# A change to a kernel

A Trainium2 kernel in raw Bass for eight cores. Each change is traced through the code before it is run; then its result is given, and at the end why.

## The reference

~~~python
import numpy as np
import jax
import jax.numpy as jnp
def _softmax(x, axis=-1):
    return jax.nn.softmax(x, axis=axis)
def _gelu(x):
    return jax.nn.gelu(x, approximate=True)
def _silu(x):
    return jax.nn.silu(x)
def _sigmoid(x):
    return jax.nn.sigmoid(x)
def _layernorm(x, axis=-1, eps=1e-5):
    m = jnp.mean(x, axis=axis, keepdims=True)
    v = jnp.var(x, axis=axis, keepdims=True)
    return (x - m) / jnp.sqrt(v + eps)
def _scatter_add(tgt, idx, src, axis=0):
    return tgt.at[idx].add(src)
def _segment_sum(src, seg, n):
    return jax.ops.segment_sum(src, seg, n)
kernel_name = 'mk_macaron_d1_jaxref_1024_ad44dd'
def setup_inputs(seed: int = 0):
    np.random.seed(seed)
    _w = jnp.asarray
    def _L0_attn_setup():
        import jax, jax.numpy as jnp
        import numpy as np
        EMBED_DIM = 1024
        NUM_HEADS = 16
        D_K = EMBED_DIM // NUM_HEADS
        MAX_LEN = 1024
        BATCH = 4
        SEQ = 1024
        key = jax.random.key(seed)
        ks = jax.random.split(key, 6)
        s = 1.0 / np.sqrt(EMBED_DIM)
        return {'x': jax.random.normal(ks[0], (BATCH, SEQ, EMBED_DIM), jnp.float32), 'Wq': jax.random.normal(ks[1], (EMBED_DIM, EMBED_DIM), jnp.float32) * s, 'bq': jnp.zeros((EMBED_DIM,), jnp.float32), 'Wk': jax.random.normal(ks[2], (EMBED_DIM, EMBED_DIM), jnp.float32) * s, 'bk': jnp.zeros((EMBED_DIM,), jnp.float32), 'Wv': jax.random.normal(ks[3], (EMBED_DIM, EMBED_DIM), jnp.float32) * s, 'bv': jnp.zeros((EMBED_DIM,), jnp.float32), 'Wo': jax.random.normal(ks[4], (EMBED_DIM, EMBED_DIM), jnp.float32) * s, 'bo': jnp.zeros((EMBED_DIM,), jnp.float32), 'rel_table': jax.random.normal(ks[5], (2 * MAX_LEN - 1, D_K), jnp.float32)}
    _L0_attn_in = _L0_attn_setup()
    def _L0_ffn_setup():
        import jax, jax.numpy as jnp
        import numpy as np
        DM = 1024
        NEXPERTS = 32
        EXPERTSETS = 4
        EXPERTSIZE = 32
        BATCH, SEQ = (4, 2048)
        key = jax.random.key(seed)
        k0, k1, k2, k3 = jax.random.split(key, 4)
        scale = 0.02
        x = jax.random.normal(k0, (BATCH, SEQ, DM), jnp.float32)
        controller = jax.random.normal(k1, (DM, NEXPERTS, EXPERTSETS), jnp.float32) * scale
        f1 = jax.random.normal(k2, (DM, NEXPERTS, EXPERTSETS, EXPERTSIZE), jnp.float32) * scale
        bias = jnp.zeros((NEXPERTS, EXPERTSETS, EXPERTSIZE), jnp.float32)
        f2 = jax.random.normal(k3, (NEXPERTS, EXPERTSETS, EXPERTSIZE, DM), jnp.float32) * scale
        return {'x': x, 'controller': controller, 'f1': f1, 'bias': bias, 'f2': f2}
    _L0_ffn_in = _L0_ffn_setup()
    _d = {
        "L0_attn_x": _L0_attn_in["x"],
        "L0_attn_Wq": _L0_attn_in["Wq"],
        "L0_attn_bq": _L0_attn_in["bq"],
        "L0_attn_Wk": _L0_attn_in["Wk"],
        "L0_attn_bk": _L0_attn_in["bk"],
        "L0_attn_Wv": _L0_attn_in["Wv"],
        "L0_attn_bv": _L0_attn_in["bv"],
        "L0_attn_Wo": _L0_attn_in["Wo"],
        "L0_attn_bo": _L0_attn_in["bo"],
        "L0_attn_rel_table": _L0_attn_in["rel_table"],
        "L0_ffn_controller": _L0_ffn_in["controller"],
        "L0_ffn_f1": _L0_ffn_in["f1"],
        "L0_ffn_bias": _L0_ffn_in["bias"],
        "L0_ffn_f2": _L0_ffn_in["f2"],
    }
    _x0 = _d["L0_attn_x"]
    _d["L0_attn_x"] = jax.random.normal(jax.random.fold_in(jax.random.key(seed), 1), (8, 2048, 1024), dtype=_x0.dtype)
    del _x0
    return _d
def reference(L0_attn_x, L0_attn_Wq, L0_attn_bq, L0_attn_Wk, L0_attn_bk, L0_attn_Wv, L0_attn_bv, L0_attn_Wo, L0_attn_bo, L0_attn_rel_table, L0_ffn_controller, L0_ffn_f1, L0_ffn_bias, L0_ffn_f2):
    def _L0_attn_ref(x, Wq, bq, Wk, bk, Wv, bv, Wo, bo, rel_table):
        import jax, jax.numpy as jnp
        import numpy as np
        EMBED_DIM = 1024
        NUM_HEADS = 16
        D_K = EMBED_DIM // NUM_HEADS
        MAX_LEN = 1024
        BATCH = 4
        SEQ = 1024
        b, n, e = x.shape
        h, d = (NUM_HEADS, D_K)
        def proj(W, bias):
            y = jnp.einsum('bne,fe->bnf', x, W) + bias
            return y.reshape(b, n, h, d).transpose(0, 2, 1, 3)
        Q = proj(Wq, bq)
        K = proj(Wk, bk)
        V = proj(Wv, bv)
        scores_content = jnp.einsum('bhid,bhjd->bhij', Q, K)
        pos = jnp.arange(n)
        rel_pos = jnp.clip(pos[:, None] - pos[None, :] + MAX_LEN - 1, 0, 2 * MAX_LEN - 2)
        rel_emb = rel_table[rel_pos]
        scores_pos = jnp.einsum('bhid,ijd->bhij', Q, rel_emb)
        scores = (scores_content + scores_pos) / np.sqrt(d).astype(np.float32)
        attn = jax.nn.softmax(scores, axis=-1)
        out = jnp.einsum('bhij,bhjd->bhid', attn, V)
        out = out.transpose(0, 2, 1, 3).reshape(b, n, e)
        return jnp.einsum('bne,fe->bnf', out, Wo) + bo
    def _L0_ffn_ref(x, controller, f1, bias, f2):
        import jax, jax.numpy as jnp
        import numpy as np
        DM = 1024
        NEXPERTS = 32
        EXPERTSETS = 4
        EXPERTSIZE = 32
        BATCH, SEQ = (4, 2048)
        B, L, d = x.shape
        t = controller.shape[1]
        g = L // t
        grouped = x.reshape(B, g, t, d)
        logits = jnp.einsum('bgtd,des->bgtes', grouped, controller)
        tie = jnp.linspace(0.0, 1e-06, t, dtype=logits.dtype).reshape(t, 1, 1)
        logits = logits + tie
        perm = (logits == jnp.max(logits, axis=-3, keepdims=True)).astype(x.dtype)
        perm = jax.lax.stop_gradient(perm)
        dispatched = jnp.einsum('bgtd,bgtes->bgesd', grouped, perm)
        inner = jax.nn.relu(jnp.einsum('bgesd,desf->bgesf', dispatched, f1) + bias)
        intermediate = jnp.einsum('bgesf,esfd->bgesd', inner, f2)
        out = jnp.einsum('bgesd,bgtes->bgtd', intermediate, perm)
        return out.reshape(B, L, d)
    x = L0_attn_x
    x = x + 0.5 * _L0_ffn_ref(_layernorm(x, axis=-1), L0_ffn_controller, L0_ffn_f1, L0_ffn_bias, L0_ffn_f2)
    x = x + _L0_attn_ref(_layernorm(x, axis=-1), L0_attn_Wq, L0_attn_bq, L0_attn_Wk, L0_attn_bk, L0_attn_Wv, L0_attn_bv, L0_attn_Wo, L0_attn_bo, L0_attn_rel_table)
    x = x + 0.5 * _L0_ffn_ref(_layernorm(x, axis=-1), L0_ffn_controller, L0_ffn_f1, L0_ffn_bias, L0_ffn_f2)
    return x
~~~

## The kernel

This version passes the check below. Parts that the changes do not touch are left out, as marked.

~~~python
import numpy as np
from contextlib import ExitStack
import concourse.bass as bass
import concourse.mybir as mybir
from concourse.bass_utils import run_bass_kernel_spmd
from concourse.ap import AP
F32 = mybir.dt.float32
AF = mybir.ActivationFunctionType
ALU = mybir.AluOpType
AX = mybir.AxisListType
S = 2048
DM = 1024
NPAIR = 8
NT = 16
NES = 128
TG = 32
FF = 32
NG = 64
QW = 2175
SCRW = 52736
class Bld:
    ENGS = ("sync", "gpsimd", "tensor", "vector", "scalar")
# ... lines 23 to 27 left out
        self.cnt = {}
    def sem(self, name):
        self.sems[name] = self.stack.enter_context(self.nc.semaphore(name))
        self.cnt[name] = 0
    def wait(self, eng, semname, val):
        if val is None or val <= 0:
            return
        s = self.sems[semname]
        self.th[eng].append(lambda e, s=s, v=val: e.wait_ge(s, v))
    def op(self, eng, fn, inc=None, n=1):
        if inc is None:
            self.th[eng].append(fn)
            return None
        self.cnt[inc] += n
        s = self.sems[inc]
        self.th[eng].append(lambda e, fn=fn, s=s, n=n: fn(e).then_inc(s, n))
        return self.cnt[inc]
    def dma(self, eng, out, in_, inc):
        return self.op(eng, lambda e, o=out, i=in_: e.dma_start(out=o, in_=i),
                       inc=inc, n=16)
def build_nc():
    nc = bass.Bass("TRN2", target_bir_lowering=False)
    x = nc.dram_tensor("x", [S, DM], F32, kind="ExternalInput").ap()
    wqt = nc.dram_tensor("wqt", [DM, DM], F32, kind="ExternalInput").ap()
    wkt = nc.dram_tensor("wkt", [DM, DM], F32, kind="ExternalInput").ap()
    wvt = nc.dram_tensor("wvt", [DM, DM], F32, kind="ExternalInput").ap()
    wot = nc.dram_tensor("wot", [DM, DM], F32, kind="ExternalInput").ap()
    bqs = nc.dram_tensor("bqs", [128, 8], F32, kind="ExternalInput").ap()
    bks = nc.dram_tensor("bks", [128, 8], F32, kind="ExternalInput").ap()
    bvrep = nc.dram_tensor("bvrep", [128, DM], F32, kind="ExternalInput").ap()
    borep = nc.dram_tensor("borep", [128, DM], F32, kind="ExternalInput").ap()
    gttd = nc.dram_tensor("gttd", [128, 2047], F32, kind="ExternalInput").ap()
    ctrlc = nc.dram_tensor("ctrlc", [128, 1024], F32, kind="ExternalInput").ap()
    f1p = nc.dram_tensor("f1p", [NES * FF, DM], F32, kind="ExternalInput").ap()
    f1bs = nc.dram_tensor("f1bs", [128, 32], F32, kind="ExternalInput").ap()
    f2r = nc.dram_tensor("f2r", [NES * FF, DM], F32, kind="ExternalInput").ap()
    identh = nc.dram_tensor("identh", [128, 128], F32, kind="ExternalInput").ap()
    maskh = nc.dram_tensor("maskh", [128, 128], F32, kind="ExternalInput").ap()
    tie4h = nc.dram_tensor("tie4h", [128, 128], F32, kind="ExternalInput").ap()
    out = nc.dram_tensor("out", [S, DM], F32, kind="ExternalOutput").ap()
    xs1 = nc.dram_tensor("xs1", [S, DM], F32).ap()
    xs2 = nc.dram_tensor("xs2", [S, DM], F32).ap()
    aofm = nc.dram_tensor("aofm", [DM, S], F32).ap()
    qsl = nc.dram_tensor("qsl", [3 * 256, QW], F32).ap()
    itb = nc.dram_tensor("itb", [NES * NG, DM], F32).ap()
    with ExitStack() as stack:
        SCR = stack.enter_context(nc.sbuf_tensor("SCR", [128, SCRW], F32))
        IDENT = stack.enter_context(nc.sbuf_tensor("IDENT", [128, 128], F32))
        TIE4 = stack.enter_context(nc.sbuf_tensor("TIE4", [128, 128], F32))
        EPS = stack.enter_context(nc.sbuf_tensor("EPS", [128, 1], F32))
        PS = stack.enter_context(nc.psum_tensor("PS", [128, 4096], F32))
        P1 = PS[:, 2560:3584]
        b = Bld(nc, stack)
        DMA_SEMS = ("ld", "sx", "so", "sp", "fba", "fbb", "fbc",
                    "fbd", "qwa", "qwb", "qwc", "gra", "grb", "grc",
                    "iwa", "iwb", "iwc", "xta", "xtb",
                    "aow", "aox", "yxa", "yxb", "yxc", "yxd",
                    "ysa", "ysb", "ysc", "ysd", "lxa", "lxb", "lxc", "lxd",
                    "rga", "rgb", "rgc", "rgd", "rha", "rhb", "rhc", "rhd",
                    "wka", "wva", "wqa")
        for s_ in DMA_SEMS + ("gm", "pe", "ac", "ve"):
            b.sem(s_)
        def barrier(eng):
            for s_ in DMA_SEMS + ("gm", "pe", "ac", "ve"):
                b.wait(eng, s_, b.cnt[s_])
        def scr(lo, hi, p0=0, p1=128):
            return SCR[p0:p1, lo:hi]
        BVR = 5120
        BQ = 7168
        BK = 7176
        STT = 7184
        XA = 7296
        HBASE = XA + 16384
        TAIL = HBASE + 16384
# ... lines 102 to 107 left out
        consts_gp = b.cnt["gm"]
        def ap(off, dims, p0=0, np_=128):
            return AP(SCR[:, :].tensor, p0 * SCRW + off, [[SCRW, np_]] + dims)
        def pap(off, dims, p0=0, np_=128):
            return AP(PS[:, :].tensor, PS[:, :].offset + p0 * 4096 + off,
                      [[4096, np_]] + dims)
        def wt(eng, *toks):
            for t in toks:
                if t is not None:
                    b.wait(eng, t[0], t[1])
        SEM = {"tensor": "pe", "scalar": "ac", "vector": "ve", "gpsimd": "gm"}
        def do(eng, fn, sig=True):
            if not sig:
                b.op(eng, fn)
                return None
            return (SEM[eng], b.op(eng, fn, inc=SEM[eng]))
        def dma(eng, out, in_, sem):
            return (sem, b.dma(eng, out, in_, sem))
        def mm(out, lhsT, rhs, start, stop, sig=False, tr=False):
            if tr:
                return do("tensor", lambda e: e.matmul(
                    out, lhsT, rhs, start=start, stop=stop,
                    is_transpose=True), sig)
            return do("tensor", lambda e: e.matmul(
                out, lhsT, rhs, start=start, stop=stop), sig)
        def emit_ln(src_hbm):
            for eng in Bld.ENGS:
                barrier(eng)
            SMALL = STT + 80
            LXS = ("lxa", "lxb", "lxc", "lxd")
            lx_ld = []
            for ch in range(4):
                src_ap = AP(src_hbm.tensor, src_hbm.offset + 512 * DM * ch,
                            [[DM, 128], [128 * DM, 4], [1, DM]])
                lx_ld.append(b.dma("sync",
                                   AP(SCR[:, :].tensor, XA + 4096 * ch,
                                      [[SCRW, 128], [DM, 4], [1, DM]]),
                                   src_ap, LXS[ch]))
            vsum = 0
            for ch in range(4):
                b.wait("vector", LXS[ch], lx_ld[ch])
                vsum = b.op("vector",
                            lambda e, ch=ch: e.reduce_sum(
                                scr(STT + 4 * ch, STT + 4 * ch + 4),
                                AP(SCR[:, :].tensor, XA + 4096 * ch,
                                   [[SCRW, 128], [DM, 4], [1, DM]]),
                                axis=AX.X),
                            inc="ve")
            for t in range(NT):
                b.wait("scalar", LXS[t // 4], lx_ld[t // 4])
                b.op("scalar",
                     lambda e, t=t: e.activation(
                         SCR[:, HBASE + 1024 * t:HBASE + 1024 * (t + 1)],
                         scr(XA + 1024 * t, XA + 1024 * (t + 1)),
                         AF.Square, accum_out=scr(STT + 16 + t, STT + 17 + t)),
                     inc="ac")
            acs = b.cnt["ac"]
            b.wait("vector", "ve", vsum)
            vmean = b.op("vector",
                         lambda e: e.tensor_scalar(
                             scr(STT + 32, STT + 48), scr(STT, STT + 16),
                             1.0 / DM, None, ALU.mult),
                         inc="ve")
            b.wait("vector", "ve", vmean)
            vmsq = b.op("vector",
                        lambda e: e.tensor_tensor(
                            scr(SMALL, SMALL + 16), scr(STT + 32, STT + 48),
                            scr(STT + 32, STT + 48), ALU.mult),
                        inc="ve")
            b.wait("vector", "ac", acs)
            b.wait("vector", "ve", vmsq)
            vvar = b.op("vector",
                        lambda e: e.scalar_tensor_tensor(
                            scr(STT + 48, STT + 64), scr(STT + 16, STT + 32),
                            1.0 / DM, scr(SMALL, SMALL + 16),
                            ALU.mult, ALU.subtract),
                        inc="ve")
            b.wait("scalar", "ve", vvar)
            b.wait("scalar", "gm", consts_gp)
            a1 = b.op("scalar",
                      lambda e: e.activation(scr(SMALL, SMALL + 16),
                                             scr(STT + 48, STT + 64),
                                             AF.Ln, bias=EPS[:, 0:1], scale=1.0),
                      inc="ac")
            b.wait("scalar", "ac", a1)
            a2 = b.op("scalar",
                      lambda e: e.activation(scr(STT + 64, STT + 80),
                                             scr(SMALL, SMALL + 16),
                                             AF.Exp, scale=-0.5),
                      inc="ac")
            b.wait("vector", "ac", a2)
            for t in range(NT):
                ht = b.op("vector",
                          lambda e, t=t: e.tensor_scalar(
                              scr(XA + 1024 * t, XA + 1024 * (t + 1)),
                              scr(XA + 1024 * t, XA + 1024 * (t + 1)),
                              scr(STT + 32 + t, STT + 33 + t),
                              scr(STT + 64 + t, STT + 65 + t),
                              ALU.subtract, ALU.mult),
                          inc="ve")
                b.wait("tensor", "ve", ht)
                b.wait("tensor", "ve", b.cnt["ve"])
                for m in range(8):
                    b.op("tensor",
                         lambda e, t=t, m=m: e.matmul(
                             P1[:, 128 * m:128 * (m + 1)],
                             scr(XA + 1024 * t + 128 * m,
                                 XA + 1024 * t + 128 * (m + 1)),
                             IDENT[:, :], start=True, stop=True,
                             is_transpose=True),
                         inc="pe")
                pev = b.cnt["pe"]
                b.wait("vector", "pe", pev)
                b.op("vector",
                     lambda e, t=t: e.tensor_copy(
                         AP(SCR[:, :].tensor, HBASE + 128 * t,
                            [[SCRW, 128], [2048, 8], [1, 128]]),
                         P1[:, 0:1024]),
                     inc="ve")
            return b.cnt["ve"]
        def emit_ffn(src_hbm, dst_hbm):
            PT, PRM, LG, BDM, BD, RM = 0, 2048, 4096, 4096, 4608, 4864
            D, H = XA, HBASE
            W1 = [TAIL + 2048 * i for i in range(4)]
            W2 = [TAIL + 2048 * i + 1024 for i in range(4)]
            ITS = (5120, TAIL + 8192, TAIL + 10240)
            CT, HFM = 5120, TAIL + 8192
            FB, MASK = TAIL + 12288, TAIL + 12320
            SUM, SQ, MEAN, VAR, RSTD, SMALL = (STT, STT + 16, STT + 32,
                                               STT + 48, STT + 64, STT + 80)
            for eng in Bld.ENGS:
                barrier(eng)
            ct_ld = dma("sync", ap(CT, [[1, 1024]]), ctrlc[:, :], "ld")
            LXS = ("lxa", "lxb", "lxc", "lxd")
            x_ld = []
# ... lines 243 to 249 left out
            WSEM = ("fba", "fbb", "fbc", "fbd")
# ... lines 251 to 265 left out
            nsing, sing_free = [0], [(), ()]
            def next_pair():
                k = npair[0] % 3
                npair[0] += 1
                return k
            def next_single():
                k = nsing[0] % 2
                nsing[0] += 1
                return k
# ... lines 275 to 287 left out
            def emit_h(ch):
                def st(base):
                    return scr(base + 4 * ch, base + 4 * ch + 4)
                wt("vector", sum_t[ch])
# ... lines 292 to 421 left out
            ITSEM = ("iwa", "iwb", "iwc")
# ... lines 423 to 456 left out
            def emit_f2(c):
                its = ITS[c % 3]
                wt("tensor", bd_t[c][1], bd_t[c][3])
                evs = []
                for nb in range(2):
                    k = next_pair()
                    wt("tensor", pair_free[k])
                    for half in range(2):
                        tok = mm(PS[:, 1024 * k + 512 * half:
                                    1024 * k + 512 * (half + 1)],
                                 ap(BD + 128 * (c % 2), [[1, 128]],
                                    64 * half, 64),
                                 ap(W2[c % 4] + 512 * nb, [[1, 512]],
                                    64 * half, 64),
                                 True, True, sig=(half == 1))
                    eng = "vector" if nb == 0 else "scalar"
                    wt(eng, tok, it_st.get(c - 3))
                    dst = ap(its + 512 * nb, [[1024, 2], [1, 512]])
                    src = PS[:, 1024 * k:1024 * (k + 1)]
                    if nb == 0:
                        ev = do("vector", lambda e, dst=dst, src=src:
                                e.tensor_copy(dst, src))
                    else:
                        ev = do("scalar", lambda e, dst=dst, src=src:
                                e.activation(dst, src, AF.Copy, scale=1.0))
                    pair_free[k] = ev
                    evs.append(ev)
                bd_free[c] = tok
                w_rd[c] = tok
                load_weights(c + 4)
                wt("gpsimd", *evs)
                it_st[c] = dma(
                    "gpsimd",
                    AP(itb.tensor, 4 * c * NG * DM,
                       [[DM, 128], [128 * DM, 2], [1, DM]]),
                    ap(its, [[1024, 2], [1, 1024]]), ITSEM[c % 3])
            for eg in range(4):
                emit_bdm(eg, 0)
                emit_bdm(eg, 1)
                for t in range(NT):
                    if t + 2 < NT:
                        emit_bdm(eg, t + 2)
                    emit_dispatch(eg, t)
# ... lines 500 to 507 left out
            IT = [D + 4096 * i for i in range(4)] + [H + 4096 * i
                                                     for i in range(4)]
            ISEM = ("rga", "rgb", "rgc", "rgd", "rha", "rhb", "rhc", "rhd")
            XT = [TAIL + 1024 * i for i in range(4)]
            XSEM = ("yxa", "yxb", "yxc", "yxd")
            SSEM = ("ysa", "ysb", "ysc", "ysd")
            last_pe = w_rd[31]
            wt("sync", last_pe, it_st[29], it_st[30], it_st[31])
            wt("gpsimd", last_pe)
            i_ld, x2_ld, c_t, s_t = {}, {}, {}, {}
            def load_it(t):
                if t >= NT:
                    return
                wt("sync", c_t.get(t - 8))
                i_ld[t] = dma("sync", ap(IT[t % 8], [[1, 4096]]),
                              AP(itb.tensor, 4 * t * DM,
                                 [[NG * DM, 128], [1, 4096]]), ISEM[t % 8])
            def load_x(t):
                if t >= NT:
                    return
                wt("gpsimd", s_t.get(t - 4))
                x2_ld[t] = dma("gpsimd", ap(XT[t % 4], [[1, 1024]]),
                               src_hbm[128 * t:128 * (t + 1), :], XSEM[t % 4])
            for t in range(7):
                load_it(t)
            for t in range(3):
                load_x(t)
            for t in range(NT):
                load_it(t + 7)
                load_x(t + 3)
                k = next_pair()
                wt("tensor", i_ld[t], pair_free[k])
                for nb in range(2):
                    for a in range(4):
                        tok = mm(pap(1024 * k + 512 * nb, [[1, 512]],
                                     32 * a, 32),
                                 ap(PRM + 128 * t + 32 * a, [[1, 32]]),
                                 ap(IT[t % 8] + 1024 * a + 512 * nb,
                                    [[1, 512]]),
                                 True, True, sig=(nb == 1 and a == 3))
                c_t[t] = tok
                wt("vector", tok, x2_ld[t])
                xo = ap(XT[t % 4], [[1, 1024]])
                y = do("vector", lambda e, xo=xo, k=k: e.scalar_tensor_tensor(
                    xo, PS[:, 1024 * k:1024 * (k + 1)], 0.5, xo,
                    ALU.mult, ALU.add))
                pair_free[k] = y
                wt("gpsimd", y)
                s_t[t] = dma("gpsimd", dst_hbm[128 * t:128 * (t + 1), :],
                             ap(XT[t % 4], [[1, 1024]]), SSEM[t % 4])
        def emit_attn(src_hbm, dst_hbm, hfm_ve):
            NEG = -3.0e38
            GT, AOT, BO2 = 0, 2048, 0
            PT = (3072, 4096)
            WQ, WK, WV = 6144, 46208, 47232
            SR = (XA, XA + 4096, XA + 8192)
            QT = XA + 12288
            KT = (TAIL + 2048, XA + 14336)
            VT = (TAIL + 4096, TAIL)
            QS = (TAIL + 8192, TAIL + 9472, TAIL + 10752)
            WO = TAIL + 2048
            AOF = HBASE
            XT = SR[2]
            MX, NM, ZZ, BQS = STT, STT + 16, STT + 32, STT + 48
            RZ, RB = TAIL + 12032, TAIL + 12160
            NIT = 16 * NPAIR
            BK_Q, BK_C, BK_T, BK_PV, BK_PJ = 0, 1024, 2048, 3072, 3584
            before = [(s_, b.cnt[s_]) for s_ in ("pe", "ac", "ve", "gm")]
            wt("tensor", ("ve", hfm_ve))
            wt("scalar", ("ve", hfm_ve), ("pe", b.cnt["pe"]))
            wt("vector", ("pe", b.cnt["pe"]))
            wt("gpsimd", *before)
            wt("sync", *before)
            def load_w(src, off, p, sem):
                return dma("sync", ap(off, [[128, 8], [1, 128]]),
                           AP(src.tensor, 128 * p,
                              [[DM, 128], [128 * DM, 8], [1, 128]]), sem)
            w_k = load_w(wkt, WK, 0, "wka")
            w_v = load_w(wvt, WV, 0, "wva")
            w_q = load_w(wqt, WQ, 0, "wqa")
            bv_ld = dma("sync", ap(BVR, [[1, 1024]]), bvrep[:, :], "sx")
            gt_ld = dma("sync", ap(GT, [[1, 2047]]), gttd[:, :], "ld")
            wt("vector", bv_ld)
            bq_tok = do("vector", lambda e: e.tensor_scalar(
                scr(BQS, BQS + 8), scr(BQ, BQ + 8), 0.125, None, ALU.mult))
            wt("scalar", bq_tok)
            state = {"pj": None, "q": [None] * 4, "k": [None, None],
                     "v": [None, None], "wk": w_k, "wv": w_v, "wq": w_q}
            def proj_qk_piece(p, dst, woff, bof, scale, wtok, nb, part):
                if part == 0:
                    wt("tensor", wtok, state["pj"])
                tok = None
                for m in (2 * part, 2 * part + 1):
                    tok = mm(PS[:, BK_PJ:BK_PJ + 512],
                             ap(woff + 128 * m, [[1, 128]]),
                             ap(HBASE + 2048 * m + 512 * nb, [[1, 512]]),
                             m == 0, m == 7, sig=(m == 7))
                if part < 3:
                    return None
                wt("scalar", tok)
                state["pj"] = do("scalar", lambda e: e.activation(
                    ap(dst + 512 * nb, [[1, 512]]), PS[:, BK_PJ:BK_PJ + 512],
                    AF.Identity, bias=scr(bof + p, bof + p + 1), scale=scale))
                return tok
            def proj_v_piece(p, c):
                wt("tensor", state["wv"] if c == 0 else None, state["pj"])
                tok = None
                for m in range(8):
                    tok = mm(PS[:, BK_PJ:BK_PJ + 128],
                             ap(HBASE + 2048 * m + 128 * c, [[1, 128]]),
                             ap(WV + 128 * m, [[1, 128]]),
                             m == 0, m == 7, sig=(m == 7))
                wt("vector", tok)
                state["pj"] = do("vector", lambda e: e.tensor_tensor(
                    ap(VT[p % 2] + 128 * c, [[1, 128]]),
                    PS[:, BK_PJ:BK_PJ + 128],
                    ap(BVR + 128 * p, [[1, 128]]), ALU.add))
                return tok
            def pieces_k(p):
                for nb in range(4):
                    for part in range(4):
                        def piece(nb=nb, part=part):
                            tok = proj_qk_piece(p, KT[p % 2], WK, BK, 1.0,
                                                state["wk"], nb, part)
                            if tok:
                                state["k"][p % 2] = state["pj"]
                            if tok and nb == 3 and p + 1 < NPAIR:
                                wt("sync", tok)
                                state["wk"] = load_w(wkt, WK, p + 1, "wka")
                        yield piece
            def pieces_v(p):
                for c in range(NT):
                    def piece(c=c):
                        tok = proj_v_piece(p, c)
                        state["v"][p % 2] = state["pj"]
                        if c == NT - 1 and p + 1 < NPAIR:
                            wt("sync", tok)
                            state["wv"] = load_w(wvt, WV, p + 1, "wva")
                    yield piece
            def pieces_q(p, nbs):
                for nb in nbs:
                    for part in range(4):
                        def piece(nb=nb, part=part):
                            tok = proj_qk_piece(p, QT, WQ, BQS, 0.125, state["wq"],
                                                nb, part)
                            if tok:
                                state["q"][nb] = state["pj"]
                            if tok and nb == 3 and p + 1 < NPAIR:
                                wt("sync", tok)
                                state["wq"] = load_w(wqt, WQ, p + 1, "wqa")
                        yield piece
            def window(q):
                if q <= 7:
                    return 0, 1151 + 128 * q, 896 - 128 * q
                return 128 * q - 896, 3071 - 128 * q, 0
# ... lines 663 to 683 left out
            QSSEM = ("qwa", "qwb", "qwc")
            def emit_qr(n, ci):
                p, q = n // 16, n % 16
                ch = qr_chunks(q)
                if ci >= len(ch):
                    return lambda: None
                o, wd, g, special = ch[ci]
                wt("tensor", state["q"][q // 4], qr_free[0], gt_ld)
                tok = None
                for h in range(2):
                    tok = mm(pap(BK_Q + 512 * h, [[1, wd]]),
                             ap(QT + 128 * q, [[1, 128]], 64 * h, 64),
                             ap(GT + g, [[1, wd]], 64 * h, 64),
                             True, True, sig=(h == 1))
                def evict():
                    slot = nqs[0] % 3
                    nqs[0] += 1
                    fill_first = special and q >= 8
                    base = QS[slot] + (128 if fill_first else 0)
                    wt("scalar", tok, qs_free[slot])
                    ev = do("scalar", lambda e: e.activation(
                        ap(base, [[640, 2], [1, wd]]),
                        pap(BK_Q, [[512, 2], [1, wd]]), AF.Copy, scale=1.0))
                    if special:
                        col = 0 if fill_first else wd - 1
                        fo = QS[slot] if fill_first else QS[slot] + wd
                        ev = do("scalar", lambda e: e.activation(
                            ap(fo, [[640, 2], [1, 128]]),
                            pap(BK_Q + col, [[512, 2], [0, 128]]),
                            AF.Copy, scale=1.0))
                    qr_free[0] = ev
                    od, wdd = o, wd
                    if special:
                        wdd = wd + 128
                        od = o - 128 if fill_first else o
                    wt("sync", ev)
                    if n >= 3 and ci == 0:
                        wt("sync", rd_tok[n - 3])
                    qs_free[slot] = dma(
                        "sync",
                        AP(qsl.tensor, (n % 3) * 256 * QW + od,
                           [[QW, 128], [128 * QW, 2], [1, wdd]]),
                        ap(QS[slot], [[640, 2], [1, wdd]]), QSSEM[slot])
                    wr_tok.setdefault(n, []).append(qs_free[slot])
                return evict
            def band(q):
                lo = max(0, 128 * (q - 8))
                hi = min(S, 128 * (q + 9))
                return lo, hi
            RDSEM = ("gra", "grb", "grc")
# ... lines 734 to 747 left out
            def sr(n, off, dims, h=None):
                if h is None:
                    return ap(SR[n % 3] + off, [[2048, 2]] + dims)
                return ap(SR[n % 3] + 2048 * h + off, dims)
# ... lines 752 to 819 left out
            def emit_rz(n):
                wt("tensor", z_tok[n], pv_free[0], rz_tok[0])
                tok = mm(PS[:, BK_PV + 128:BK_PV + 256], ap(RB, [[1, 128]]),
                         IDENT[:, :], True, True, sig=True, tr=True)
                rz_ps[0] = tok
            def evict_rz():
                wt("scalar", rz_ps[0], pv_free[0])
                rz_tok[0] = do("scalar", lambda e: e.activation(
                    ap(RZ, [[1, 128]]), PS[:, BK_PV + 128:BK_PV + 256],
                    AF.Copy, scale=1.0))
# ... lines 830 to 864 left out
            def emit_pv(n, g):
# ... lines 866 to 880 left out
                if g == 3:
# ... lines 882 to 886 left out
                    pv_free[0] = do("vector", lambda e: e.tensor_tensor(
                        ap(AOT + 512 * slot + 128 * (q % 4), [[1, 128]]),
                        PS[:, BK_PV:BK_PV + 128],
                        ap(RZ, [[1, 128]]), ALU.mult))
                    if q % 4 == 3:
                        wt("gpsimd", pv_free[0])
                        ao_tok[slot] = dma(
                            "gpsimd",
                            AP(aofm.tensor, 128 * p * S + 512 * (q // 4),
                               [[S, 128], [1, 512]]),
                            ap(AOT + 512 * slot, [[1, 512]]),
                            "aow" if slot == 0 else "aox")
                        last_ao[0] = ao_tok[slot]
            for piece in [*pieces_k(0), *pieces_q(0, range(4)), *pieces_v(0)]:
                piece()
            for n in (0, 1):
                for ci in range(4):
# ... lines 904 to 906 left out
            for n in range(NIT):
                p, q = n // 16, n % 16
                if q == 0:
                    queue = []
                    if p > 0:
                        queue += pieces_q(p, (3,))
                    if p + 1 < NPAIR:
                        queue += pieces_k(p + 1)
                        queue += pieces_v(p + 1)
                        queue += pieces_q(p + 1, range(3))
                    done = 0
# ... lines 918 to 972 left out
            XSEM = ("xta", "xtb")
            SSEM = ("so", "sp")
# ... lines 975 to 980 left out
            for t in range(NT):
# ... lines 982 to 996 left out
                y = do("vector", lambda e, xo=xo: e.tensor_tensor(
                    ap(xo, [[1, 1024]]), ap(xo, [[1, 1024]]),
                    ap(BO2, [[1, 1024]]), ALU.add))
                wt("sync", y)
                st_tok[t] = dma("sync", dst_hbm[128 * t:128 * (t + 1), :],
                                ap(xo, [[1, 1024]]), SSEM[t % 2])
                if t + 2 < NT:
                    wt("sync", st_tok[t])
                    xt_ld[t + 2] = dma("sync", ap(xo, [[1, 1024]]),
                                       src_hbm[128 * (t + 2):128 * (t + 3), :],
                                       XSEM[t % 2])
        for eng in ("vector", "scalar", "tensor", "gpsimd"):
            b.wait(eng, "ld", consts_ld)
        emit_ffn(x, xs1)
        emit_attn(xs1, xs2, emit_ln(xs1))
        emit_ffn(xs2, out)
        for s_ in ("so", "sp", "ysa", "ysb", "ysc", "ysd"):
            b.wait("sync", s_, b.cnt[s_])
        with nc.Block() as block:
            @block.sync
            def _(sync):
                for f in b.th["sync"]:
                    f(sync)
            @block.gpsimd
            def _(gpsimd):
                for f in b.th["gpsimd"]:
                    f(gpsimd)
            @block.tensor
            def _(tensor):
                for f in b.th["tensor"]:
                    f(tensor)
            @block.vector
            def _(vector):
                for f in b.th["vector"]:
                    f(vector)
            @block.scalar
            def _(scalar):
                for f in b.th["scalar"]:
                    f(scalar)
    return nc
def _host_prep(inputs):
# ... lines 1038 to 1058 left out
    g["tie4h"] = np.broadcast_to(np.tile(tie, 4), (128, 128))
# ... lines 1060 to 1070 left out
    return np.stack(outs, axis=0).astype(np.float32)
~~~

## The check

Each version is built for the chip and then run in the instruction-level simulator with its race detector on. The run must end, and the outputs must be finite and agree with the reference within bounds. A version can fail by a data race, a semaphore race, a deadlock, NaN or inf, wrong values, a read of memory that it has not written, or a refusal by the build. The simulator fills memory that was never written with NaN and refuses most reads of bytes that still belong to an earlier tile.

## Change 1, to the kernel above

~~~diff
--- before.py
+++ after.py
@@ -76,7 +76,6 @@
         TIE4 = stack.enter_context(nc.sbuf_tensor("TIE4", [128, 128], F32))
         EPS = stack.enter_context(nc.sbuf_tensor("EPS", [128, 1], F32))
         PS = stack.enter_context(nc.psum_tensor("PS", [128, 4096], F32))
-        P1 = PS[:, 2560:3584]
         b = Bld(nc, stack)
         DMA_SEMS = ("ld", "sx", "so", "sp", "fba", "fbb", "fbc",
                     "fbd", "qwa", "qwb", "qwc", "gra", "grb", "grc",
@@ -130,102 +129,36 @@
                     is_transpose=True), sig)
             return do("tensor", lambda e: e.matmul(
                 out, lhsT, rhs, start=start, stop=stop), sig)
-        def emit_ln(src_hbm):
-            for eng in Bld.ENGS:
-                barrier(eng)
-            SMALL = STT + 80
-            LXS = ("lxa", "lxb", "lxc", "lxd")
-            lx_ld = []
-            for ch in range(4):
-                src_ap = AP(src_hbm.tensor, src_hbm.offset + 512 * DM * ch,
-                            [[DM, 128], [128 * DM, 4], [1, DM]])
-                lx_ld.append(b.dma("sync",
-                                   AP(SCR[:, :].tensor, XA + 4096 * ch,
-                                      [[SCRW, 128], [DM, 4], [1, DM]]),
-                                   src_ap, LXS[ch]))
-            vsum = 0
-            for ch in range(4):
-                b.wait("vector", LXS[ch], lx_ld[ch])
-                vsum = b.op("vector",
-                            lambda e, ch=ch: e.reduce_sum(
-                                scr(STT + 4 * ch, STT + 4 * ch + 4),
-                                AP(SCR[:, :].tensor, XA + 4096 * ch,
-                                   [[SCRW, 128], [DM, 4], [1, DM]]),
-                                axis=AX.X),
-                            inc="ve")
-            for t in range(NT):
-                b.wait("scalar", LXS[t // 4], lx_ld[t // 4])
-                b.op("scalar",
-                     lambda e, t=t: e.activation(
-                         SCR[:, HBASE + 1024 * t:HBASE + 1024 * (t + 1)],
-                         scr(XA + 1024 * t, XA + 1024 * (t + 1)),
-                         AF.Square, accum_out=scr(STT + 16 + t, STT + 17 + t)),
-                     inc="ac")
-            acs = b.cnt["ac"]
-            b.wait("vector", "ve", vsum)
-            vmean = b.op("vector",
-                         lambda e: e.tensor_scalar(
-                             scr(STT + 32, STT + 48), scr(STT, STT + 16),
-                             1.0 / DM, None, ALU.mult),
-                         inc="ve")
-            b.wait("vector", "ve", vmean)
-            vmsq = b.op("vector",
-                        lambda e: e.tensor_tensor(
-                            scr(SMALL, SMALL + 16), scr(STT + 32, STT + 48),
-                            scr(STT + 32, STT + 48), ALU.mult),
-                        inc="ve")
-            b.wait("vector", "ac", acs)
-            b.wait("vector", "ve", vmsq)
-            vvar = b.op("vector",
-                        lambda e: e.scalar_tensor_tensor(
-                            scr(STT + 48, STT + 64), scr(STT + 16, STT + 32),
-                            1.0 / DM, scr(SMALL, SMALL + 16),
-                            ALU.mult, ALU.subtract),
-                        inc="ve")
-            b.wait("scalar", "ve", vvar)
-            b.wait("scalar", "gm", consts_gp)
-            a1 = b.op("scalar",
-                      lambda e: e.activation(scr(SMALL, SMALL + 16),
-                                             scr(STT + 48, STT + 64),
-                                             AF.Ln, bias=EPS[:, 0:1], scale=1.0),
-                      inc="ac")
-            b.wait("scalar", "ac", a1)
-            a2 = b.op("scalar",
-                      lambda e: e.activation(scr(STT + 64, STT + 80),
-                                             scr(SMALL, SMALL + 16),
-                                             AF.Exp, scale=-0.5),
-                      inc="ac")
-            b.wait("vector", "ac", a2)
-            for t in range(NT):
-                ht = b.op("vector",
-                          lambda e, t=t: e.tensor_scalar(
-                              scr(XA + 1024 * t, XA + 1024 * (t + 1)),
-                              scr(XA + 1024 * t, XA + 1024 * (t + 1)),
-                              scr(STT + 32 + t, STT + 33 + t),
-                              scr(STT + 64 + t, STT + 65 + t),
-                              ALU.subtract, ALU.mult),
-                          inc="ve")
-                b.wait("tensor", "ve", ht)
-                b.wait("tensor", "ve", b.cnt["ve"])
-                for m in range(8):
-                    b.op("tensor",
-                         lambda e, t=t, m=m: e.matmul(
-                             P1[:, 128 * m:128 * (m + 1)],
-                             scr(XA + 1024 * t + 128 * m,
-                                 XA + 1024 * t + 128 * (m + 1)),
-                             IDENT[:, :], start=True, stop=True,
-                             is_transpose=True),
-                         inc="pe")
-                pev = b.cnt["pe"]
-                b.wait("vector", "pe", pev)
-                b.op("vector",
-                     lambda e, t=t: e.tensor_copy(
-                         AP(SCR[:, :].tensor, HBASE + 128 * t,
-                            [[SCRW, 128], [2048, 8], [1, 128]]),
-                         P1[:, 0:1024]),
-                     inc="ve")
-            return b.cnt["ve"]
-        def emit_ffn(src_hbm, dst_hbm):
+        def emit_ln_tile(t, src, dst, ready, dst_free):
+            SUM, SQ, MEAN, VAR, RSTD, SMALL = (STT, STT + 16, STT + 32,
+                                               STT + 48, STT + 64, STT + 80)
+            def st(base):
+                return scr(base + t, base + t + 1)
+            x_ap, h_ap = ap(src, [[1, 1024]]), ap(dst, [[1, 1024]])
+            wt("scalar", ready, *dst_free)
+            sq = do("scalar", lambda e: e.activation(
+                h_ap, x_ap, AF.Square, accum_out=st(SQ)))
+            wt("vector", ready)
+            v = do("vector", lambda e: e.reduce_sum(st(SUM), x_ap, axis=AX.X))
+            wt("vector", v)
+            v = do("vector", lambda e: e.tensor_scalar(
+                st(MEAN), st(SUM), 1.0 / DM, None, ALU.mult))
+            wt("vector", v)
+            v = do("vector", lambda e: e.tensor_tensor(
+                st(SMALL), st(MEAN), st(MEAN), ALU.mult))
+            wt("vector", v, sq)
+            v = do("vector", lambda e: e.scalar_tensor_tensor(
+                st(VAR), st(SQ), 1.0 / DM, st(SMALL), ALU.mult, ALU.subtract))
+            wt("scalar", v)
+            a = do("scalar", lambda e: e.activation(
+                st(VAR), st(VAR), AF.Ln, bias=EPS[:, 0:1], scale=1.0))
+            wt("scalar", a)
+            a = do("scalar", lambda e: e.activation(
+                st(RSTD), st(VAR), AF.Exp, scale=-0.5))
+            wt("vector", a)
+            return do("vector", lambda e: e.tensor_scalar(
+                h_ap, x_ap, st(MEAN), st(RSTD), ALU.subtract, ALU.mult))
+        def emit_ffn(src_hbm):
             PT, PRM, LG, BDM, BD, RM = 0, 2048, 4096, 4096, 4608, 4864
             D, H = XA, HBASE
             W1 = [TAIL + 2048 * i for i in range(4)]
@@ -505,36 +438,38 @@
                     if cl > 0:
                         emit_f2(c - 1)
             emit_f2(31)
-            IT = [D + 4096 * i for i in range(4)] + [H + 4096 * i
-                                                     for i in range(4)]
+            return dict(last=(w_rd[31], it_st[29], it_st[30], it_st[31]),
+                        next_pair=next_pair, pair_free=pair_free)
+        def emit_combine(ffn, src_hbm, dst_hbm, IT, XT, per_tile=None):
+            PRM = 2048
+            NI, NX = len(IT), len(XT)
             ISEM = ("rga", "rgb", "rgc", "rgd", "rha", "rhb", "rhc", "rhd")
-            XT = [TAIL + 1024 * i for i in range(4)]
             XSEM = ("yxa", "yxb", "yxc", "yxd")
             SSEM = ("ysa", "ysb", "ysc", "ysd")
-            last_pe = w_rd[31]
-            wt("sync", last_pe, it_st[29], it_st[30], it_st[31])
-            wt("gpsimd", last_pe)
-            i_ld, x2_ld, c_t, s_t = {}, {}, {}, {}
+            next_pair, pair_free = ffn["next_pair"], ffn["pair_free"]
+            wt("sync", *ffn["last"])
+            wt("gpsimd", *ffn["last"])
+            i_ld, x2_ld, c_t, s_t, used = {}, {}, {}, {}, {}
             def load_it(t):
                 if t >= NT:
                     return
-                wt("sync", c_t.get(t - 8))
-                i_ld[t] = dma("sync", ap(IT[t % 8], [[1, 4096]]),
+                wt("sync", c_t.get(t - NI))
+                i_ld[t] = dma("sync", ap(IT[t % NI], [[1, 4096]]),
                               AP(itb.tensor, 4 * t * DM,
-                                 [[NG * DM, 128], [1, 4096]]), ISEM[t % 8])
+                                 [[NG * DM, 128], [1, 4096]]), ISEM[t % NI])
             def load_x(t):
                 if t >= NT:
                     return
-                wt("gpsimd", s_t.get(t - 4))
-                x2_ld[t] = dma("gpsimd", ap(XT[t % 4], [[1, 1024]]),
-                               src_hbm[128 * t:128 * (t + 1), :], XSEM[t % 4])
-            for t in range(7):
+                wt("gpsimd", s_t.get(t - NX), *used.get(t - NX, ()))
+                x2_ld[t] = dma("gpsimd", ap(XT[t % NX], [[1, 1024]]),
+                               src_hbm[128 * t:128 * (t + 1), :], XSEM[t % NX])
+            for t in range(NI - 1):
                 load_it(t)
-            for t in range(3):
+            for t in range(NX - 1):
                 load_x(t)
             for t in range(NT):
-                load_it(t + 7)
-                load_x(t + 3)
+                load_it(t + NI - 1)
+                load_x(t + NX - 1)
                 k = next_pair()
                 wt("tensor", i_ld[t], pair_free[k])
                 for nb in range(2):
@@ -542,20 +477,23 @@
                         tok = mm(pap(1024 * k + 512 * nb, [[1, 512]],
                                      32 * a, 32),
                                  ap(PRM + 128 * t + 32 * a, [[1, 32]]),
-                                 ap(IT[t % 8] + 1024 * a + 512 * nb,
+                                 ap(IT[t % NI] + 1024 * a + 512 * nb,
                                     [[1, 512]]),
                                  True, True, sig=(nb == 1 and a == 3))
                 c_t[t] = tok
                 wt("vector", tok, x2_ld[t])
-                xo = ap(XT[t % 4], [[1, 1024]])
+                xo = ap(XT[t % NX], [[1, 1024]])
                 y = do("vector", lambda e, xo=xo, k=k: e.scalar_tensor_tensor(
                     xo, PS[:, 1024 * k:1024 * (k + 1)], 0.5, xo,
                     ALU.mult, ALU.add))
                 pair_free[k] = y
                 wt("gpsimd", y)
                 s_t[t] = dma("gpsimd", dst_hbm[128 * t:128 * (t + 1), :],
-                             ap(XT[t % 4], [[1, 1024]]), SSEM[t % 4])
-        def emit_attn(src_hbm, dst_hbm, hfm_ve):
+                             ap(XT[t % NX], [[1, 1024]]), SSEM[t % NX])
+                if per_tile is not None:
+                    used[t] = per_tile(t, XT[t % NX], y)
+            return [s_t[t] for t in range(NT - NX, NT)]
+        def emit_attn(ffn, in_hbm, src_hbm, dst_hbm):
             NEG = -3.0e38
             GT, AOT, BO2 = 0, 2048, 0
             PT = (3072, 4096)
@@ -568,16 +506,13 @@
             WO = TAIL + 2048
             AOF = HBASE
             XT = SR[2]
-            MX, NM, ZZ, BQS = STT, STT + 16, STT + 32, STT + 48
+            MX, NM, ZZ, BQS = STT, STT + 16, STT + 32, STT + 96
             RZ, RB = TAIL + 12032, TAIL + 12160
             NIT = 16 * NPAIR
             BK_Q, BK_C, BK_T, BK_PV, BK_PJ = 0, 1024, 2048, 3072, 3584
-            before = [(s_, b.cnt[s_]) for s_ in ("pe", "ac", "ve", "gm")]
-            wt("tensor", ("ve", hfm_ve))
-            wt("scalar", ("ve", hfm_ve), ("pe", b.cnt["pe"]))
-            wt("vector", ("pe", b.cnt["pe"]))
-            wt("gpsimd", *before)
-            wt("sync", *before)
+            HX = (TAIL, TAIL + 1024)
+            next_pair, pair_free = ffn["next_pair"], ffn["pair_free"]
+            wt("sync", *ffn["last"])
             def load_w(src, off, p, sem):
                 return dma("sync", ap(off, [[128, 8], [1, 128]]),
                            AP(src.tensor, 128 * p,
@@ -586,16 +521,17 @@
             w_v = load_w(wvt, WV, 0, "wva")
             w_q = load_w(wqt, WQ, 0, "wqa")
             bv_ld = dma("sync", ap(BVR, [[1, 1024]]), bvrep[:, :], "sx")
-            gt_ld = dma("sync", ap(GT, [[1, 2047]]), gttd[:, :], "ld")
             wt("vector", bv_ld)
             bq_tok = do("vector", lambda e: e.tensor_scalar(
                 scr(BQS, BQS + 8), scr(BQ, BQ + 8), 0.125, None, ALU.mult))
             wt("scalar", bq_tok)
+            h_tok = {}
             state = {"pj": None, "q": [None] * 4, "k": [None, None],
                      "v": [None, None], "wk": w_k, "wv": w_v, "wq": w_q}
             def proj_qk_piece(p, dst, woff, bof, scale, wtok, nb, part):
                 if part == 0:
-                    wt("tensor", wtok, state["pj"])
+                    wt("tensor", wtok, state["pj"], h_tok[4 * nb + 2],
+                       h_tok[4 * nb + 3])
                 tok = None
                 for m in (2 * part, 2 * part + 1):
                     tok = mm(PS[:, BK_PJ:BK_PJ + 512],
@@ -610,7 +546,8 @@
                     AF.Identity, bias=scr(bof + p, bof + p + 1), scale=scale))
                 return tok
             def proj_v_piece(p, c):
-                wt("tensor", state["wv"] if c == 0 else None, state["pj"])
+                wt("tensor", state["wv"] if c == 0 else None, state["pj"],
+                   h_tok[c])
                 tok = None
                 for m in range(8):
                     tok = mm(PS[:, BK_PJ:BK_PJ + 128],
@@ -897,8 +834,47 @@
                             ap(AOT + 512 * slot, [[1, 512]]),
                             "aow" if slot == 0 else "aox")
                         last_ao[0] = ao_tok[slot]
-            for piece in [*pieces_k(0), *pieces_q(0, range(4)), *pieces_v(0)]:
+            hx_t, tr_t = {}, {}
+            todo = []
+            pk, pq, pv = (list(pieces_k(0)), list(pieces_q(0, range(4))),
+                          list(pieces_v(0)))
+            def emit_h_tr(t):
+                k = next_pair()
+                wt("tensor", hx_t[t], pair_free[k])
+                for m in range(8):
+                    tok = mm(PS[:, 1024 * k + 128 * m:1024 * k + 128 * (m + 1)],
+                             ap(HX[t % 2] + 128 * m, [[1, 128]]),
+                             IDENT[:, :], True, True, sig=(m == 7), tr=True)
+                tr_t[t] = tok
+                wt("scalar", tok)
+                h_tok[t] = do("scalar", lambda e: e.activation(
+                    ap(HBASE + 128 * t, [[2048, 8], [1, 128]]),
+                    PS[:, 1024 * k:1024 * (k + 1)], AF.Copy, scale=1.0))
+                pair_free[k] = h_tok[t]
+                if t % 4 == 3:
+                    nb = t // 4
+                    todo.extend(pk[4 * nb:4 * nb + 4] + pq[4 * nb:4 * nb + 4]
+                                + pv[4 * nb:4 * nb + 4])
+            def per_tile(t, src, y):
+                if t >= 1:
+                    emit_h_tr(t - 1)
+                hx_t[t] = emit_ln_tile(t, src, HX[t % 2], y,
+                                       (tr_t.get(t - 2),))
+                for _ in range(3):
+                    if todo:
+                        todo.pop(0)()
+                return (hx_t[t],)
+            stores = emit_combine(ffn, in_hbm, src_hbm, SR,
+                                  [TAIL + 8192 + 1024 * i for i in range(3)],
+                                  per_tile)
+            emit_h_tr(NT - 1)
+            wt("sync", ("pe", b.cnt["pe"]))
+            gt_ld = dma("sync", ap(GT, [[1, 2047]]), gttd[:, :], "ld")
+            for piece in todo:
                 piece()
+            qr_free[0], c_free[0], t_free[0] = pair_free
+            wt("scalar", *stores)
+            wt("gpsimd", ("pe", b.cnt["pe"]), ("ve", b.cnt["ve"]))
             for n in (0, 1):
                 for ci in range(4):
                     emit_qr(n, ci)()
@@ -1007,9 +983,12 @@
                                        XSEM[t % 2])
         for eng in ("vector", "scalar", "tensor", "gpsimd"):
             b.wait(eng, "ld", consts_ld)
-        emit_ffn(x, xs1)
-        emit_attn(xs1, xs2, emit_ln(xs1))
-        emit_ffn(xs2, out)
+        ffn = emit_ffn(x)
+        emit_attn(ffn, x, xs1, xs2)
+        ffn = emit_ffn(xs2)
+        emit_combine(ffn, xs2, out,
+                     [XA + 4096 * i for i in range(8)],
+                     [TAIL + 1024 * i for i in range(4)])
         for s_ in ("so", "sp", "ysa", "ysb", "ysc", "ysd"):
             b.wait("sync", s_, b.cnt[s_])
         with nc.Block() as block:
~~~

### Trace

1. The diff, in order.
 - `P1` (PSUM 2560:3584) is removed.
 - `emit_ln` goes with its opening barrier, and `emit_ln_tile` normalises one tile, with stats in STT+0..95.
 - `emit_ffn` now stops after `emit_f2(31)` and returns tokens.
 - `emit_combine` takes `IT`, `XT`, `per_tile`. Its gpsimd wait grows to all of `ffn["last"]`.
 - `emit_attn` moves BQS to STT+96, drops the `before` waits, adds `HX`, and loads `gt_ld` later.
 - `proj_qk_piece` and `proj_v_piece` gain `h_tok` waits.
 - `emit_h_tr`, `per_tile` and the `todo` schedule are new, as are the hand-over waits and the new calls at the end.

2. Addresses. XA=7296, HBASE=23680, TAIL=40064.
 - In the first combine, IT is SR: 7296..19584. XT is TAIL+8192..11264, and HX is TAIL..TAIL+2048.
 - WK is TAIL+6144..7168, WV is TAIL+7168..8192, WQ is 6144..7168 and BVR is 5120..6144.
 - KT[0] is TAIL+2048..4096, VT[0] is TAIL+4096..6144 and QT is 19584..21632.
 - The regions live together are disjoint. BQS occupies STT+96..104, beyond SMALL (STT+80..96) and below XA (STT+112). PRM at 2048..4096 is untouched by these.

3. Can the first loads overwrite live FFN data? IT lies on D, which matmuls read. WK and WV lie on W1[3] and W2[3]. WQ and BVR lie on ITS[0], and XT lies on ITS[1] and ITS[2]. The sync queue has `wt("sync", *ffn["last"])` and gpsimd has the same. `w_rd[31]` is the last FFN matmul, and the Trainium skill's TensorE page says matmuls complete in program order. `it_st[29..31]` sit on iwc, iwa, iwb, so all three ITS slots are drained and itb is fully written.

4. Combine loop, slot counts. The prologue loads IT 0,1 and XT 0,1.
 - t=0: `load_it(2)` waits `c_t.get(-1)`, which is none; slot 2 is fresh.
 - t=1: `load_it(3)` goes to slot 0 behind `c_t[0]`. `load_x(3)` waits `s_t[0]` and `used[0]=(hx_t[0],)`.
 - t=7: slot 0 is reloaded for tile 9 behind tile 6's matmul, store and LN.
 - t=13 loads tile 15; t=14 and 15 return early.
 Does `hx_t` cover the scalar Square reading XT? Its vector op waits `a`, a scalar increment later than `sq` on a FIFO queue. It does. Each load semaphore has one transfer in flight, since the previous one on it was consumed first.

5. LN tile. `y` is waited by scalar (`ready`) and by vector before `reduce_sum`. Each vector step waits the previous one, which the skill's VectorE page asks for between a statistic and its use. `wt("vector", v, sq)` precedes reading SQ, Ln waits `v`, Exp waits `a`, and the final `tensor_scalar` waits Exp. That last wait also orders the Square's junk write to `h_ap` before the vector overwrite. EPS was already needed by the FFN's own normalisation; its wait is in the barrier that opens `emit_ffn`.

6. HX reuse. Tile t takes slot t%2, and scalar waits `tr_t.get(t-2)`. At t=2, `emit_h_tr(1)` has just run and tr_t[0] was set at t=1. At t=15 it is tr_t[13]. At t=0 and 1 HX covers W1[0] and W2[0]; `y` waits a combine matmul, later than every FFN matmul. Every HX read is completed before reuse.

7. PSUM pairs. Three pairs rotate: combine 0 takes pair 0; combine 1 takes pair 1; h_tr(0) takes pair 2; combine 2 takes pair 0 behind `y` of tile 0; h_tr(1) takes pair 1 behind `y` of tile 1. Each user waits `pair_free[k]` and stores its evict token. Eight 128-column fp32 transposes fill exactly two banks, one bank per instruction. The scalar evict reads 1024 words into `[[2048,8],[1,128]]` at HBASE+128t, the layout the projections read.

8. BK_PJ is bank 7, which belongs to the FFN's single slots, and `state["pj"]` starts as None. Could a late FFN evict still read it? The first piece waits `h_tok[2]` and `h_tok[3]`, which cover every earlier scalar op. Tensor has also waited `hx_t[3]`, covering earlier vector ops. Bank 7 is free, and bank 6 by the same waits.

9. Piece order. `emit_h_tr(3)` runs at t=4 and adds K0 to K3, Q0 to Q3, V0 to V3: twelve pieces. Three pops at t=4..7 empty it. The same holds for 8..11 and 12..15. `emit_h_tr(15)` adds the last twelve, run by the closing loop. One K group spans t=4 and t=5, and the matmuls between go to banks 0..5, so no start clears bank 7's bits. Within a group PJ passes from scalar to vector evicts through `state["pj"]`. Column block nb needs h tiles 4nb..4nb+3, which `h_tok[4nb+3]` covers.

10. Does this deadlock? At t, tensor does combine t, tr(t-1), then pieces. Tr(t-1) waits `hx_t[t-1]`, issued on vector one trip earlier. Scalar's h evict waits tr(t-1), then Square waits `y` of t. V evicts come after `hx_t[t]` on vector and wait only for piece matmuls. Sync waits `c_t[t-1]`; the weight reloads for p=1 are emitted after all combine loads. Each wait points at something emitted earlier, so there is no cycle.

11. HBASE is first written by scalar at h_tok[0], after tr(0), later than all FFN matmuls. QT, KT[0] and VT[0] overlay FFN areas in the same position. `gt_ld` overwrites 0..2047 after `wt("sync", ("pe", ...))`. `emit_qr` reads `gt_ld` only when called later, so the name is bound.

12. Hand-over. QS (TAIL+8192..12032) lies over XT. `wt("scalar", *stores)` covers tiles 13..15, one per slot, and LN reads finished before h_tok[15]. RZ and RB begin at TAIL+12032, above XT; the ITS[2] store under them was waited by gpsimd before the x loads that `y` depends on. SR refills are behind pe waits on both sync and gpsimd. Attention's MX, NM, ZZ overlay LN stats whose readers precede h_tok[15].

13. `qr_free[0], c_free[0], t_free[0] = pair_free` maps pairs 0,1,2 to 0, 1024, 2048, matching BK_Q, BK_C, BK_T. The declarations of `c_free` and `t_free` are left out. Even with other entries there, tensor has already waited h_tok[15], which follows all evicts of the pairs.

14. xs1 is re-read at the end of attention. The stores reach sync through scalar's wait and its `ev` tokens, and earlier stores through gpsimd's `s_t` waits. The second `emit_ffn` opens with the full barrier, and the last combine restores eight IT slots at XA..XA+32768 and four XT at TAIL. The final sync waits include all ys semaphores.

15. Weighing. No fault was found. The riskiest new access is the projection matmul into bank 7 without a barrier, closed by `h_tok[4 * nb + 2], h_tok[4 * nb + 3]`. Next is QS over XT, closed by `wt("scalar", *stores)`. The residue is the hidden code around `c_free`, `t_free` and the reads in softmax. The forecast is a pass.

Verdict before the run: it passes the check (chance of passing: 84 in 100).

### Result

The version passed the check. It also gave the right result on a Trainium2 chip.

## Why change 1 passed

A near version gave wrong values:

~~~text
output 0 (8, 2048, 1024): relative error 3.607e-02 (under 2e-2 is asked for); farthest at (0, 917, 504): -0.19955381751060486 for -0.6764635443687439
~~~

From that version to this one:

~~~diff
--- before.py
+++ after.py
@@ -507,5 +507,5 @@
             AOF = HBASE
             XT = SR[2]
-            MX, NM, ZZ, BQS = STT, STT + 16, STT + 32, STT + 48
+            MX, NM, ZZ, BQS = STT, STT + 16, STT + 32, STT + 96
             RZ, RB = TAIL + 12032, TAIL + 12160
             NIT = 16 * NPAIR
~~~

The easiest break is the address of the scaled query bias. `bq_tok` writes `scr(BQS, BQS + 8)` before `emit_combine` starts. `emit_ln_tile` then writes, per tile, one column in each of six statistics blocks: SUM, SQ, MEAN, VAR, RSTD and SMALL fill STT..STT+96. `proj_qk_piece` reads `scr(bof + p, bof + p + 1)` only afterwards. The line `MX, NM, ZZ, BQS = STT, STT + 16, STT + 32, STT + 96` puts the bias at STT+96..104, above SMALL and below XA, which is STT+112.

In the near version BQS was STT+48, the base of VAR. Tiles 0 to 7 wrote STT+48..56, exactly the eight bias columns. The in-place `AF.Ln` left a log-variance in each, so pair p took tile p's column as its query bias instead of 0.125 times `bq`, which is zero in the inputs. The values were finite and every access was ordered by tokens, so the run reported only `relative error 3.607e-02`. That one line is the whole difference.

The kernel before the change also used STT+48. There `emit_ln` had finished with VAR before `bq_tok` was issued, because vector had waited `a2`.

The deciding rule comes from the code: no later write may touch a value's columns before the value's last read. The chip run of the passing version was also right.

The trace in hindsight. The forecast was right. Step 2 decided it: it placed "BQS occupies STT+96..104, beyond SMALL (STT+80..96) and below XA (STT+112)", which recounts correctly. It did not say that the old STT+48 would now be overwritten by VAR after `bq_tok`, and step 15 ranked other accesses as riskier.

Step 7's absolute pair numbers assume that the FFN leaves `npair[0]` at a multiple of three, which left-out lines decide; its `pair_free[k]` argument does not need them. Step 13 rests partly on the unseen `c_free` and `t_free`. The result settles those doubts as far as the check goes.

To carry over. When a phase is split into per-tile work interleaved with the next phase, list every scratch column the per-tile code writes and check it against values the next phase now computes beforehand and reads later.
